# A change to a kernel

A Trainium2 kernel in raw Bass. Each change is traced through the code before it is run; then its result is given, and at the end why.

## The inputs

The reference program's inputs, by name, type and shape:

~~~text
L0_attn_x: float32 [8, 512, 128]
L0_attn_ln_g: float32 [128]
L0_attn_ln_b: float32 [128]
L0_attn_Wq: float32 [128, 128]
L0_attn_bq: float32 [128]
L0_attn_Wk: float32 [128, 128]
L0_attn_bk: float32 [128]
L0_attn_Wv: float32 [128, 128]
L0_attn_bv: float32 [128]
L0_attn_Wp: float32 [128, 128]
L0_attn_Wo: float32 [128, 128]
L0_attn_bo: float32 [128]
L0_attn_u_bias: float32 [16, 8]
L0_attn_v_bias: float32 [16, 8]
L0_ffn_rW: float32 [128, 8]
L0_ffn_rb: float32 [8]
L0_ffn_W1: float32 [8, 128, 512]
L0_ffn_b1: float32 [8, 512]
L0_ffn_W2: float32 [8, 512, 128]
L0_ffn_b2: float32 [8, 128]
L0_ffn_sW1: float32 [2, 128, 512]
L0_ffn_sb1: float32 [2, 512]
L0_ffn_sW2: float32 [2, 512, 128]
L0_ffn_sb2: float32 [2, 128]
L0_c: float32 [8, 128]
L0_wmod: float32 [128, 768]
L1_attn_Wq: float32 [128, 128]
L1_attn_Wk: float32 [128, 128]
L1_attn_Wv: float32 [128, 128]
L1_attn_Wo: float32 [128, 128]
L1_attn_lq1: float32 [8]
L1_attn_lk1: float32 [8]
L1_attn_lq2: float32 [8]
L1_attn_lk2: float32 [8]
L1_ffn_router_w: float32 [8, 128]
L1_ffn_router_b: float32 [8]
L1_ffn_w1: float32 [8, 128, 512]
L1_ffn_b1: float32 [8, 512]
L1_ffn_w2: float32 [8, 512, 128]
L1_ffn_b2: float32 [8, 128]
L1_ffn_gamma: float32 [128]
L1_ffn_beta: float32 [128]
L1_c: float32 [8, 128]
L1_wmod: float32 [128, 768]
~~~

## The kernel

This version passes the check below. Parts that the changes do not touch are left out, as marked.

~~~python
import math
from contextlib import ExitStack
import numpy as np
import concourse.bass as bass
from concourse import mybir
F32 = mybir.dt.float32
BF16 = mybir.dt.bfloat16
ALU = mybir.AluOpType
ACT = mybir.ActivationFunctionType
AX_X = mybir.AxisListType.X
P = 128
B = 8
S = 512
# ... lines 14 to 16 left out
GH = 4
# ... lines 18 to 20 left out
KC = PARTS * DH
KM = 64
# ... lines 23 to 26 left out
NE = 8
NSH = 2
HALF = S // 2
WIN = S + HALF
MAX_ROW = KM + KC
K_BUFS = 3
# ... lines 33 to 43 left out
def build(nc, a, out):
    with ExitStack() as ctx:
        def sb(name, shape, dt=F32, scope=ctx):
            return scope.enter_context(nc.sbuf_tensor(name, shape, dt))
        def sem(name):
            return ctx.enter_context(nc.semaphore(name))
# ... lines 50 to 68 left out
        identb = sb("identb", [P, P], BF16)
# ... lines 70 to 80 left out
        tab_hi = sb("tab_hi", [P, WIN], BF16)
# ... lines 82 to 85 left out
        rows = sb("rows", [1, P + NE])
# ... lines 87 to 94 left out
        ones_col = sb("ones_col", [P, 1])
# ... lines 96 to 121 left out
        S_DVE = ["eps", "ones", "bias_u", "bias_v", "bias_sh", "identb", "masks", "mask_main", "mask_up4", "tab_hi", "t1_lo", "t1_hi", "silu_1p", "silu_r", "silu",
# ... lines 123 to 136 left out
        const_loads = [(ident[:, :], a["c_ident"]), (masks_f[:, :], fixed["masks"]),
# ... lines 138 to 141 left out
                       (rows[:, :], a["rows"]), (wmod[:, :, :], a["wmod"]),
# ... lines 143 to 160 left out
        def setup_v(v):
            vec_e = nc.vector
            vec_e.memset(eps_col[:, :], EPS).then_inc(setup_dve, 1)
            vec_e.memset(ones_col[:, :], 1.0).then_inc(setup_dve, 1)
# ... lines 165 to 168 left out
            vec_e.tensor_copy(identb[:, :], ident[:, :]).then_inc(setup_dve, 1)
# ... lines 170 to 172 left out
            vec_e.tensor_copy(tab_hi[:, :], tab_f[:, :]).then_inc(setup_dve, 1)
            v.wait_ge(setup_dve, sat(S_DVE, "tab_hi"))
            vec_e.tensor_tensor(tx[0:KM], tab_f[0:KM], tab_hi[0:KM], ALU.subtract).then_inc(setup_dve, 1)
            vec_e.tensor_copy(tx[KM:P], tab_hi[KM:P]).then_inc(setup_dve, 1)
# ... lines 177 to 261 left out
        kx = [hsb(f"kx{i}", [P, GH, 2, HALF + 1], BF16) for i in range(K_BUFS)]
        qx = [hsb(f"qx{i}", [MAX_ROW + 1, 2, GH, S], BF16) for i in range(K_BUFS)]
        kt3 = [hsb(f"kt3_{i}", [MAX_ROW + 1, 3, GH, S], BF16) for i in range(K_BUFS)]
        qvs = [hsb(f"qvs{i}", [2 * KC, GH, S], BF16) for i in range(2)]
        wps = [hsb(f"wps{i}", [2 * KC, GH, 2 * P], BF16) for i in range(2)]
# ... lines 267 to 269 left out
        a_f32 = hsb("a_f32", [P, 2, 2, HALF + 1])
        a_hi, a_lo = hsb("a_hi", [P, 2, 2, HALF + 1], BF16), hsb("a_lo", [P, 2, 2, HALF + 1], BF16)
# ... lines 272 to 348 left out
        def split_part(queue, eng, i, src, parts, remainder, steps, tag, b):
# ... lines 350 to 352 left out
            eng.tensor_tensor(parts[i][:, :], src[:, :], ones_col[:, :].broadcast_to([P, S]), ALU.mult).then_inc(steps.sem, 1)
# ... lines 354 to 497 left out
        def proj_pool(g):
            def split_weights(e, count):
                ones = ones_col[:, :].broadcast_to([P, HID])
                at = slice(e, e + 1) if isinstance(e, int) else bass.ds(e, 1)
# ... lines 502 to 516 left out
        def proj_a(act):
            def values(b):
# ... lines 519 to 522 left out
                for t in range(NB):
                    last = nc.scalar.copy(vx[:, :, t, :, 0:DH],
                                          bank[3][:, t * P:(t + 1) * P].rearrange("p (g h d) -> p g h d", g=HG, h=GH))
                last.then_inc(p2_act.sem, 1)
            def edges(b):
                act.wait_ge(edge_stored.sem, edge_stored.at(16 * b))
                act.wait_ge(p2_pe.sem, p2_pe.at("edge", b))
                nc.scalar.copy(edge[:, 0:S - 1], bank[5][:, 0:S - 1]).then_inc(p2_act.sem, 1)
# ... lines 531 to 553 left out
        def proj_t(pe):
# ... lines 555 to 571 left out
            def project_v(b):
                pe.wait_ge(p2_act.sem, p2_act.at("v_x", b - 1))
                nc.tensor.matmul(bank[2][:, :], w0[:, 2 * P:3 * P], xn[:, :], start=True, stop=True).then_inc(p2_pe.sem, 1)
                for t in range(NB):
                    nc.tensor.matmul(bank[3][:, t * P:(t + 1) * P], xn[:, t * P:(t + 1) * P], w0[:, 3 * P:4 * P],
                                     start=True, stop=False)
                    mm = nc.tensor.matmul(bank[3][:, t * P:(t + 1) * P], ones_row[:, :], rows[:, 0:P],
# ... lines 579 to 598 left out
                if project_of is not None:
                    project_v(project_of)
                    edges(project_of)
            pe.wait_ge(p_init, 4)
            for t in range(PROJ_STAGES - 1):
                body(*elements(t, PROJ_STAGES))
            with pe.Fori(PROJ_STAGES - 1, B) as t:
                body(*elements(t, PROJ_STAGES))
            for t in range(B, B + PROJ_STAGES - 1):
                body(*elements(t, PROJ_STAGES))
        h0_rot_loaded = [Count(f"h0_rot_loaded{i}") for i in range(2)]
        h0_qk_loaded = [Count(f"h0_qk_loaded{i}") for i in range(K_BUFS)]
        h0_built = [Count(f"h0_built{i}") for i in range(K_BUFS)]
        h0_val_loaded = [Count(f"h0_val_loaded{i}") for i in range(2)]
        h0_neg_sent = Count("h0_neg_sent")
        h0_out_stored = Count("h0_out_stored")
        h0_rot_ready, h0_rot_used, h0_added = Count("h0_rot_ready"), Count("h0_rot_used"), Count("h0_added")
        h0_proj_ready, h0_proj_used = Count("h0_proj_ready"), Count("h0_proj_used")
        h0_split = Count("h0_split")
        h0_max_ready, h0_max_used, h0_padded = Count("h0_max_ready"), Count("h0_max_used"), Count("h0_padded")
        h0_turned, h0_negated = Count("h0_turned"), Count("h0_negated")
# ... lines 620 to 630 stand in the diff
        FRONT_AT = {x: i for i, x in enumerate(FRONT)}
        front_bank, exp_ring, out_bank0, extra_bank = bank[0:3], bank[3:6], bank[6], bank[7]
        RING = len(front_bank)
        def front_place(kind, off, u):
            return FRONT_AT[(kind, off, u)] % RING
        def earlier_tenant(at):
            if at >= RING:
                return at - RING, 0
            return max(q for q in range(len(FRONT)) if q % RING == at % RING), 1
        START = ([("rot", 0, u) for u in range(N_ROT)] + [("proj", 0, 0), ("proj", 0, 1)]
                 + [("rot", 1, u) for u in range(N_ROT)] + [("proj", 1, 0), ("proj", 1, 1)]
                 + [("max", 0, u) for u in range(N_MAX)] + [("turn", 0, 0)]
                 + [("rot", 2, u) for u in range(N_ROT)] + [("proj", 2, 0)])
        OFF = {("proj", 0): 3, ("proj", 1): 2}
        def at(queue, count, value):
            due = count.at(value)
            if isinstance(due, int):
                return due
            reg = queue.alloc_register()
            queue.reg_mov(reg, due)
            return queue.snap(reg)
# ... lines 652 to 675 left out
        def h0_next(k, off):
            return (k + off) % K_BUFS
        def h0_sp(sp):
            def load_rot(n, par):
                sp.wait_ge(h0_rot_ready.sem, h0_rot_ready.at(N_ROT * (n - 1)))
                sp.dma_start(qvs[par][0:KC].rearrange("k h n -> k (h n)"), one(qv_d, n)).then_inc(h0_rot_loaded[par].sem, 16)
                sp.dma_start(wps[par][0:KC].rearrange("k h n -> k (h n)"), one(ws_d, n % HG)).then_inc(h0_rot_loaded[par].sem, 16)
            def load_qk(n, k):
                sp.wait_ge(h0_exp_ready.sem, h0_exp_ready.at(N_EXP * (n - K_BUFS + 1)))
                sp.dma_start(qx[k][KM:KM + KC].rearrange("k x h n -> k x (h n)"),
                             one(qs_d, n).unsqueeze(1).broadcast_to([KC, 2, GH * S])).then_inc(h0_qk_loaded[k].sem, 16)
                sp.dma_start(kt3[k][KM:KM + KC].rearrange("k x h n -> k x (h n)"),
                             one(ks_d, n).unsqueeze(1).broadcast_to([KC, 3, GH * S])).then_inc(h0_qk_loaded[k].sem, 16)
            def load_val(n, par):
                sp.wait_ge(h0_pv_done.sem, h0_pv_done.at(NB * (n - 1)))
                sp.dma_start(val[par][:, :, :, :].rearrange("p t h d -> p (t h d)"), one(vx_d, n)).then_inc(h0_val_loaded[par].sem, 16)
            def assemble(n, k):
                sp.wait_ge(h0_split.sem, h0_split.at(4 * (n + 1)))
                sp.wait_ge(h0_exp_ready.sem, h0_exp_ready.at(N_EXP * (n - K_BUFS + 1)))
                for x in range(2):
                    hi, lo = a_hi[KM * x:KM * x + KM], a_lo[KM * x:KM * x + KM]
                    sp.dma_start(kx[k][0:KM, 2 * x:2 * x + 2].rearrange("r q f n -> r (q f n)"),
                                 hi.rearrange("r q f n -> r (q f n)")).then_inc(h0_built[k].sem, 16)
                    sp.dma_start(kx[k][KM:P, 2 * x:2 * x + 2].rearrange("r q f n -> r (q f n)"),
                                 lo.rearrange("r q f n -> r (q f n)")).then_inc(h0_built[k].sem, 16)
                    for up in range(2):
                        sp.dma_start(qx[k][0:KM, up, 2 * x:2 * x + 2].rearrange("r q (f n) -> r (q f) n", f=2),
                                     hi[:, :, :, up:up + HALF].rearrange("r q f n -> r (q f) n")).then_inc(h0_built[k].sem, 16)
            def send_max(n, k):
                sp.wait_ge(h0_negated.sem, h0_negated.at(n + 1))
                for h in range(GH):
                    sp.dma_start(qx[k][MAX_ROW:MAX_ROW + 1, :, h, :],
                                 neg_max[32 * h:32 * h + 1, :].unsqueeze(1).broadcast_to([1, 2, S])).then_inc(h0_neg_sent.sem, 16)
                sp.dma_start(one(nm_d, n), neg_max[0:P:32, :]).then_inc(h0_neg_sent.sem, 16)
            def store(n):
                sp.wait_ge(h0_copied.sem, h0_copied.at(n + 1))
                sp.dma_start(one(o_d, n).rearrange("r h n -> h r n"), out_sb[:, :]).then_inc(h0_out_stored.sem, 16)
            def group(g, k, par, first=False, ahead=4):
                if ahead >= 2:
                    load_qk(g + 2, h0_next(k, 2))
                if not first:
                    store(g - 1)
                if ahead >= 1:
                    load_val(g + 1, 1 - par)
                if ahead >= 2:
                    assemble(g + 2, h0_next(k, 2))
                if ahead >= 4:
# ... lines 723 to 739 stand in the diff
                for k in range(GROUP_LOOP):
                    group(GROUP_LOOP * r + k, k % K_BUFS, k % 2)
            for g in range(GROUP_LOOP * GROUP_ROUNDS, NG):
                group(g, g % K_BUFS, g % 2, ahead=min(4, NG - 1 - g))
            store(NG - 1)
            sp.wait_ge(h0_out_stored.sem, h0_out_stored.at(16 * NG))
            sp.wait_ge(h0_neg_sent.sem, h0_neg_sent.at(SENT * NG))
        def h0_t(pe):
            def rotate(g, off, par, times, h):
                n = g + off
                for x in range(2):
                    dst = front_free(pe, g, "rot", 3, 2 * h + x)
                    if h == 0 and x == 0:
                        pe.wait_ge(h0_rot_loaded[par].sem, h0_rot_loaded[par].at(32 * (times + 1)))
                    nc.tensor.matmul(dst[:, :], wps[par][:, HEADS[h], x * P:(x + 1) * P], qvs[par][:, HEADS[h], :],
                                     start=True, stop=True).then_inc(h0_rot_ready.sem, 1)
            def project(g, off, pair):
                n = g + off
                dst = front_free(pe, g, "proj", off, pair)
                pe.wait_ge(h0_added.sem, h0_added.at(GH * n + 2 * pair + 2))
                pe.wait_ge(h0_proj_used.sem, h0_proj_used.at(2 * n + pair))
                for x in range(2):
                    rows, src = slice(KM * x, KM * x + KM), a_full[:, 2 * pair + x]
                    for f in range(2):
                        mm = nc.tensor.matmul(dst[rows, f * HALF:(f + 1) * HALF], proj_w[:, f * KM:(f + 1) * KM],
                                         src[:, f * HALF:(f + 1) * HALF], start=(f == 0), stop=True, skip_group_check=True)
                if pair:
                    for x in range(2):
                        mm = nc.tensor.matmul(extra_bank[KM * x:KM * x + KM, 0:2], proj_w[:, 0:KM], a_full[:, x:GH:2, HALF],
                                              start=True, stop=True, skip_group_check=True)
                mm.then_inc(h0_proj_ready.sem, 1)
            def max_unit(g, k, times, u):
# ... lines 772 to 776 left out
                if ib < NB:
                    i0, w = ib * P, (ib + 1) * P
                    mm = nc.tensor.matmul(dst[:, 0:w], qx[k][0:MAX_ROW, 0, h, i0:w], kt3[k][0:MAX_ROW, LOW[ib // 2], h, 0:w],
                                          start=True, stop=True, skip_group_check=True)
                    if w < S:
                        mm = nc.tensor.matmul(dst[:, w:S], qx[k][0:MAX_ROW, 1, h, i0:w], kt3[k][0:MAX_ROW, UP[ib // 2], h, w:S],
                                              start=False, stop=True, skip_group_check=True)
                else:
                    for t in range(NB):
                        cols = slice(t * P, (t + 1) * P)
                        nc.tensor.matmul(dst[:, cols], qx[k][0:MAX_ROW, 1, h, cols], kt3[k][0:MAX_ROW, UP[t // 2], h, cols],
                                         start=(t == 0), stop=False, skip_group_check=True)
                    mm = nc.tensor.matmul(dst[:, :], identb[:, :], mask_up4[:, :], start=False, stop=True, skip_group_check=True)
                mm.then_inc(h0_max_ready.sem, 1)
            def turn(g):
# ... lines 792 to 794 left out
                for ib in range(NB):
                    mm = nc.tensor.matmul(dst[:, ib * P:(ib + 1) * P], max_pad[:, ib, :], identb[:, :], start=True, stop=True)
                mm.then_inc(h0_turned.sem, 1)
            def scores(dst, cols, k, h, j0, f, up, i_lo, i_hi, start, stop):
                c0 = j0 - HALF * f + (0 if up else S)
                a0, a1 = i_lo - HALF * f + up, i_hi - HALF * f + up
                nc.tensor.matmul(dst[:, cols], tx[:, c0:c0 + P], kx[k][:, h, f, a0:a1], start=start, stop=False,
                                 skip_group_check=True)
                return nc.tensor.matmul(dst[:, cols], kt3[k][0:MAX_ROW + 1, (UP if up else LOW)[f], h, j0:j0 + P],
                                        qx[k][0:MAX_ROW + 1, up, h, i_lo:i_hi], start=False, stop=stop, skip_group_check=True)
# ... lines 805 to 811 left out
            def exp_unit(g, k, jb, h):
# ... lines 813 to 815 left out
                pieces = [(f, 1, max(0, f * HALF), min(j0, f * HALF + HALF)) for f in range(2)]
                pieces += [(f, 0, max(j0, f * HALF), f * HALF + HALF) for f in range(2)]
                pieces = [x for x in pieces if x[2] < x[3]]
                for i, (f, up, i_lo, i_hi) in enumerate(pieces):
                    mm = scores(dst, slice(i_lo, i_hi), k, h, j0, f, up, i_lo, i_hi, start=(i == 0), stop=(i == len(pieces) - 1))
                mm.then_inc(h0_exp_ready.sem, 1)
            def exp_diag(g, k, jb):
                dst, j0 = exp_free(g, jb * (GH + 1) + GH), jb * P
                for h in range(GH):
                    mm = scores(dst, slice(h * P, (h + 1) * P), k, h, j0, jb // 2, 1, j0, j0 + P, start=(h == 0), stop=(h == GH - 1))
# ... lines 826 to 834 left out
                mm.then_inc(h0_pv_done.sem, 1)
            def period(g, k, par, k_times, par_times, first=False, ahead=4):
                k1_, t1_ = h0_next(k, 1), k_times + (k + 1) // K_BUFS
                for s in range(NB * GH):
                    if ahead >= 1 and s < N_MAX // 2:
                        for u in (2 * s, 2 * s + 1):
                            max_unit(g, k1_, t1_, u)
                    if s == 2 and ahead >= 2:
                        project(g, 2, 1)
                    if ahead >= 3 and s == 10:
                        rotate(g, 3, 1 - par, par_times + (par + 3) // 2, 0)
                    if ahead >= 1 and s == 11:
                        turn(g)
                    if ahead >= 3 and 11 <= s < 14:
                        rotate(g, 3, 1 - par, par_times + (par + 3) // 2, s - 10)
                    if s == 15 and ahead >= 3:
                        project(g, 3, 0)
                    exp_unit(g, k, s // GH, s % GH)
                    if s % GH == GH - 1:
                        exp_diag(g, k, s // GH)
                    if s == 3 and not first:
# ... lines 856 to 862 stand in the diff
                project(n - 3, 3, 0)
                if n == 0:
# ... lines 865 to 870 stand in the diff
            for g in range(GROUP_LOOP):
                period(g, g % K_BUFS, g % 2, g // K_BUFS, g // 2, first=(g == 0))
            with pe.Fori(1, GROUP_ROUNDS) as r:
                for j in range(GROUP_LOOP):
                    period(GROUP_LOOP * r + j, j % K_BUFS, j % 2, (GROUP_LOOP // K_BUFS) * r + j // K_BUFS,
                           (GROUP_LOOP // 2) * r + j // 2)
            for g in range(GROUP_LOOP * GROUP_ROUNDS, NG):
                period(g, g % K_BUFS, g % 2, g // K_BUFS, g // 2, ahead=min(4, NG - 1 - g))
            values(NG - 1, (NG - 1) % K_BUFS, (NG - 1) % 2, (NG - 1) // 2, NB - 1)
        def h0_v(v):
            ve = nc.vector
            def rotation(n, h):
                for x, (dst, table) in enumerate(((rot_c, rot_cos), (rot_s, rot_sin))):
                    if x == 0:
                        v.wait_ge(h0_added.sem, h0_added.at(GH * n + h - 1))
                    v.wait_ge(h0_rot_ready.sem, h0_rot_ready.at(N_ROT * n + 2 * h + x + 1))
                    ve.tensor_tensor(dst[h % 2][:, :], front_bank[front_place("rot", 3, 2 * h + x)][:, :], table[:, :],
                                     ALU.mult).then_inc(h0_rot_used.sem, 1)
            def maxima(n):
                for u in range(N_MAX):
# ... lines 891 to 894 left out
                    v.wait_ge(h0_init, H0_INIT)
# ... lines 896 to 899 left out
                                                ).then_inc(h0_max_used.sem, 1)
                    else:
                        ve.tensor_reduce(row_max_diag[:, h, :], src[:, :].rearrange("p (t j) -> p t j", t=NB), AX_X,
                                         ALU.max).then_inc(h0_max_used.sem, 1)
                v.wait_ge(h0_max_used.sem, h0_max_used.at(N_MAX * (n + 1)))
                v.wait_ge(h0_turned.sem, h0_turned.at(n))
                ve.tensor_tensor(max_pad[:, :, 0:P:32].rearrange("p t h -> p h t"), row_max[:, :, :], row_max_diag[:, :, :],
                                 ALU.max).then_inc(h0_padded.sem, 1)
            def negate(n):
                v.wait_ge(h0_turned.sem, h0_turned.at(n + 1))
                v.wait_ge(h0_neg_sent.sem, h0_neg_sent.at(SENT * n))
                ve.tensor_scalar(neg_max[:, :], front_bank[front_place("turn", 1, 0)][:, :], -1.0, None,
                                 ALU.mult).then_inc(h0_negated.sem, 1)
            def period(g, ahead=4):
                if ahead >= 1:
                    maxima(g + 1)
                if ahead >= 3:
                    rotation(g + 3, 0)
                if ahead >= 1:
                    negate(g + 1)
# ... lines 920 to 941 stand in the diff
                    rotation(n, h)
                if n == 1:
                    maxima(0)
                    negate(0)
            for g in range(GROUP_LOOP):
                period(g)
            with v.Fori(1, GROUP_ROUNDS) as r:
                for j in range(GROUP_LOOP):
                    period(GROUP_LOOP * r + j)
            for g in range(GROUP_LOOP * GROUP_ROUNDS, NG):
                period(g, ahead=min(4, NG - 1 - g))
        def h0_g(q):
            eng = nc.gpsimd
            def add(n, h):
                q.wait_ge(h0_rot_used.sem, h0_rot_used.at(N_ROT * n + 2 * h + 2))
                q.wait_ge(h0_proj_ready.sem, h0_proj_ready.at(2 * n))
                eng.tensor_tensor(a_full[:, h], rot_c[h % 2][:, :], rot_s[h % 2][:, :], ALU.add).then_inc(h0_added.sem, 1)
            def split_pair(n, k, times, pair):
                if pair == 0:
                    q.wait_ge(h0_built[k].sem, h0_built[k].at(BUILD * times))
                due = at(q, h0_proj_used, 2 * n + 2)
                q.wait_ge(h0_init, H0_INIT)
# ... lines 964 to 969 left out
            def cut(g, k, jb):
# ... lines 971 to 973 left out
                q.wait_ge(h0_init, H0_INIT)
# ... lines 975 to 980 left out
                q.wait_ge(h0_init, H0_INIT)
# ... lines 982 to 987 left out
            def period(g, k, k_times, first=False, ahead=4):
                if not first:
                    cut(g - 1, h0_next(k, 2), NB - 1)
                if ahead >= 2:
                    split_pair(g + 2, h0_next(k, 1), k_times + (k + 1) // K_BUFS + 1, 0)
                    split_pair(g + 2, h0_next(k, 1), k_times + (k + 1) // K_BUFS + 1, 1)
# ... lines 994 to 1003 left out
            q.wait_ge(h0_init, H0_INIT)
# ... lines 1005 to 1010 left out
            for g in range(GROUP_LOOP):
                period(g, g % K_BUFS, g // K_BUFS, first=(g == 0))
            with q.Fori(1, GROUP_ROUNDS) as r:
                for j in range(GROUP_LOOP):
                    period(GROUP_LOOP * r + j, j % K_BUFS, (GROUP_LOOP // K_BUFS) * r + j // K_BUFS)
            for g in range(GROUP_LOOP * GROUP_ROUNDS, NG):
                period(g, g % K_BUFS, g // K_BUFS, ahead=min(4, NG - 1 - g))
            cut(NG - 1, (NG - 1) % K_BUFS, NB - 1)
        def h0_a(act):
            def evict(g, off, pair):
# ... lines 1021 to 1024 left out
                last = nc.scalar.copy(a_f32[:, pair, :, 0:HALF], src[:, :].rearrange("p (f n) -> p f n", f=2))
                if pair:
                    last = nc.scalar.copy(a_f32[:, :, 0, HALF], extra_bank[:, 0:2])
                last.then_inc(h0_proj_used.sem, 1)
            def out(g):
                act.wait_ge(h0_pv_done.sem, h0_pv_done.at(NB * (g + 1)))
                act.wait_ge(h0_out_stored.sem, h0_out_stored.at(16 * g))
                nc.scalar.copy(out_sb[:, :], out_bank0[:, :]).then_inc(h0_copied.sem, 1)
            def period(g, k, first=False, ahead=4):
                for s in range(NB * GH):
                    jb, h = s // GH, s % GH
                    if s == 3 and ahead >= 2:
                        evict(g, 2, 1)
                    if s == 6 and not first:
                        out(g - 1)
                    if h == 0:
                        act.wait_ge(h0_pv_done.sem, h0_pv_done.at(NB * g + jb - 2))
                    act.wait_ge(h0_exp_ready.sem, h0_exp_ready.at(N_EXP * g + (GH + 1) * jb + h + 1))
                    nc.scalar.activation(prob[(k + jb) % 3][:, h, :], exp_ring[((GH + 1) * jb + h) % 3][:, :], ACT.Exp,
                                         scale=SCALE).then_inc(h0_exp_used.sem, 1)
                    if h == GH - 1:
                        act.wait_ge(h0_cut.sem, h0_cut.at(NB * g + jb))
                        act.wait_ge(h0_exp_ready.sem, h0_exp_ready.at(N_EXP * g + (GH + 1) * (jb + 1)))
                        nc.scalar.activation(prob_diag[:, :, :].rearrange("p h n -> p (h n)"),
                                             exp_ring[((GH + 1) * jb + GH) % 3][:, :], ACT.Exp,
# ... lines 1050 to 1060 stand in the diff
                for j in range(GROUP_LOOP):
                    period(GROUP_LOOP * r + j, j % K_BUFS)
            for g in range(GROUP_LOOP * GROUP_ROUNDS, NG):
                period(g, g % K_BUFS, ahead=min(4, NG - 1 - g))
            out(NG - 1)
        ffn_scope = ExitStack()
        def fsb(name, shape, dt=F32):
            return sb(name, shape, dt, ffn_scope)
        num, den = fsb("num", [P, S]), fsb("den", [P, S])
        negm = fsb("negm", [P, S], BF16)
        edge_in, v_next = fsb("edge_in", [P, S]), fsb("v_next", [P, S])
        new_max = fsb("new_max", [P, S])
        arg, wgt = fsb("arg", [P, 2, S]), fsb("wgt", [P, 2, S])
        head = fsb("head", [P, S])
        x1, x1_kept, x2 = fsb("x1", [P, S]), fsb("x1_kept", [P, S]), fsb("x2", [P, S])
        h_hi, h_lo = fsb("h_hi", [P, S], BF16), fsb("h_lo", [P, S], BF16)
        modn, mod_kept = fsb("modn", [P, 6]), fsb("mod_kept", [P, 6])
        logits = fsb("logits", [P, NB, NE])
        top = fsb("top", [P, NB])
        cmp_gt, cmp_eq = fsb("cmp_gt", [P, NB, NE, NE]), fsb("cmp_eq", [P, NB, NE, NE])
        rank, raw = fsb("rank", [P, NB, NE]), fsb("raw", [P, NB, NE])
# ... lines 1082 to 1125 left out
        def ffn_sp(sp):
            def loads(b):
# ... lines 1128 to 1131 left out
                for hg in range(HG):
                    sp.dma_start(negm[32 * hg:32 * hg + 32, :], groups(nm_d, b)[hg].unsqueeze(0).broadcast_to([DH, GH, S])
# ... lines 1134 to 1183 left out
        def ffn_v(v):
# ... lines 1185 to 1213 left out
            def router(b):
# ... lines 1215 to 1219 left out
                ve.tensor_tensor(raw[:, :, :], logits[:, :, :], top[:, :].unsqueeze(2).broadcast_to([P, NB, NE]),
                                 ALU.subtract).then_inc(f1_dve.sem, 1)
                other = logits[:, :, :].unsqueeze(2).broadcast_to([P, NB, NE, NE])
                this = logits[:, :, :].unsqueeze(3).broadcast_to([P, NB, NE, NE])
# ... lines 1224 to 1228 left out
                ve.tensor_tensor(eq_v, eq_v, tie_low[:, :].unsqueeze(1).broadcast_to([P, NB, NE * NE]),
# ... lines 1230 to 1244 left out
                ve.tensor_tensor(w_tok[:, :, :], w_tok[:, :, :], top[:, :].unsqueeze(2).broadcast_to([P, NB, NE]),
# ... lines 1246 to 1373 left out
        def ffn_a(act):
# ... lines 1375 to 1387 left out
            def values(b):
                act.wait_ge(f3_pe.sem, f3_pe.at("v_x", b))
                act.wait_ge(v1_stored.sem, v1_stored.at(16 * b))
                for t in range(NB):
                    src = bank[7][:, t * P:(t + 1) * P].rearrange("p (g h d) -> p g h d", g=HG, h=2)
                    for x in range(2):
                        last_copy = nc.scalar.copy(vx1[:, :, t, x:GH:2, 0:2 * DH], src)
# ... lines 1395 to 1423 left out
        def ffn_t(pe):
            def up(b, i):
                for c in range(HC):
                    pe.wait_ge(gelu_done.sem, gelu_done.at(NX * HC * b + HC * i + c - 3))
                    w = slice(c * P, (c + 1) * P)
# ... lines 1429 to 1455 left out
            def router(b):
                pe.wait_ge(f1_dve.sem, f1_dve.at("c_mod", b))
                for t in range(NB):
                    nc.tensor.matmul(bank[6][:, t * NE:(t + 1) * NE], ht[:, t * P:(t + 1) * P], router_w[:, :],
                                     start=True, stop=False)
                    mm = nc.tensor.matmul(bank[6][:, t * NE:(t + 1) * NE], ones_row[:, :], rows[:, P:P + NE],
# ... lines 1462 to 1517 left out
                if ahead is not None:
                    turn_weights(ahead)
            def last(b):
                mean_d(b)
                ln1.var(pe, "d", b, f3_act, f3_pe)
                project_q(b)
                project_k(b)
                project_v(b)
            three_stages(pe, stage1, last, both)
        H1_BUFS = 4
        EXP_BANKS = 4
        MAX_BANKS = 3
        KP = 2 * KC
        h1_scope = ExitStack()
        q_h1 = [sb(f"q_h1{i}", [KP + GH, GH, S], BF16, h1_scope) for i in range(H1_BUFS)]
        k_h1 = [sb(f"k_h1{i}", [KP + GH, GH, S], BF16, h1_scope) for i in range(H1_BUFS)]
        val_h1 = [sb(f"val_h1{i}", [P, NB, GH, 32], F32, h1_scope) for i in range(H1_BUFS)]
        prob_h1 = [sb(f"prob_h1{i}", [P, GH, S - i * P], F32, h1_scope) for i in range(NB)]
        junk_h1 = [sb(f"junk_h1{i}", [P, S], BF16, h1_scope) for i in range(MAX_BANKS)]
        row_max1 = sb("row_max1", [P, GH, NB], F32, h1_scope)
        max_pad1 = sb("max_pad1", [P, NB, P], BF16, h1_scope)
# ... lines 1539 to 1546 stand in the diff
        h1_padded = Count("h1_padded")
        h1_turned = Count("h1_turned")
        h1_negated = Count("h1_negated")
        h1_neg_max = Count("h1_neg_max")
        h1_exp_ready = Count("h1_exp_ready")
        h1_exp_used = Count("h1_exp_used")
        h1_pv_done = Count("h1_pv_done")
        h1_copied = Count("h1_copied")
        h1_stored = Count("h1_stored")
        UNITS = NB * GH
        exp_ring1, max_ring1 = bank[0:4], bank[4:7]
        turn_bank1 = max_ring1[UNITS % MAX_BANKS]
        def due_at(queue, count, value):
            due = count.at(value)
            if isinstance(due, int):
                return due
            reg = queue.alloc_register()
            queue.reg_mov(reg, due)
            return queue.snap(reg)
        def following(g, k, r):
            if isinstance(g, int) and g + 1 >= NG:
# ... lines 1568 to 1586 stand in the diff
            for k in range(H1_BUFS):
                group(NG - H1_BUFS + k, k, NG // H1_BUFS - 1)
            sp.wait_ge(h1_stored.sem, h1_stored.at(16 * NG))
        def h1_t(pe):
            def max_unit(n, k, r, m):
                h, ib = m // NB, m % NB
                dst = max_ring1[m % MAX_BANKS]
                if m == 0:
                    pe.wait_ge(h1_loaded[k].sem, h1_loaded[k].at(48 * (r + 1)))
                if m == 1:
                    pe.wait_ge(h1_negated.sem, h1_negated.at(n))
                else:
                    pe.wait_ge(h1_max_used.sem, h1_max_used.at(UNITS * n + (m - 2 if m > 2 else -m // 2)))
                i0, w = ib * P, (ib + 1) * P
                nc.tensor.matmul(dst[:, 0:w], q_h1[k][0:KP, h, i0:w], k_h1[k][0:KP, h, 0:w], start=True, stop=True
                                 ).then_inc(h1_max_ready.sem, 1)
            def turn_maxima(n):
                pe.wait_ge(h1_padded.sem, h1_padded.at(n + 1))
                for ib in range(NB):
                    mm = nc.tensor.matmul(turn_bank1[:, ib * P:(ib + 1) * P], max_pad1[:, ib, :], identb[:, :],
                                          start=True, stop=True)
                mm.then_inc(h1_turned.sem, 1)
            def exp_unit(g, k, u):
# ... lines 1610 to 1614 left out
                nc.tensor.matmul(dst[:, j0:S], k_h1[k][:, h, j0:j0 + P], q_h1[k][:, h, j0:S], start=True, stop=False,
                                 skip_group_check=True)
                nc.tensor.matmul(dst[:, j0:j0 + P], identb[:, :], mask_t_low, start=False, stop=True,
                                 skip_group_check=True).then_inc(h1_exp_ready.sem, 1)
            def values(g, k, jb):
                pe.wait_ge(h1_exp_used.sem, h1_exp_used.at(UNITS * g + GH * (jb + 1)))
                if jb == 0:
                    pe.wait_ge(h1_copied.sem, h1_copied.at(g))
                j0 = jb * P
                for h in range(GH):
                    mm = nc.tensor.matmul(out_bank[32 * h:32 * h + 32, j0:S], val_h1[k][:, jb, h, :],
                                          prob_h1[jb][:, h, :], start=(jb == 0), stop=(jb == NB - 1),
                                          skip_group_check=True)
                mm.then_inc(h1_pv_done.sem, 1)
            def group(g, k, r, first=False):
                ahead = following(g, k, r)
                m = 0
                for s in range(UNITS):
                    if ahead is not None:
                        for _ in range(min(2 - s % 2, UNITS - m)):
                            max_unit(*ahead, m)
                            m += 1
                    exp_unit(g, k, s)
                    if s == 2 and not first:
                        values(g - 1, (k - 1) % H1_BUFS, NB - 1)
                    if s % GH == 2 and s > GH:
# ... lines 1641 to 1650 stand in the diff
                for k in range(H1_BUFS):
                    group(H1_BUFS * r + k, k, r)
            r = NG // H1_BUFS - 1
            for k in range(H1_BUFS):
                group(H1_BUFS * r + k, k, r)
            values(NG - 1, H1_BUFS - 1, NB - 1)
        def h1_v(v):
            ve = nc.vector
            def row_maxima(n, h):
                for ib in range(NB):
                    m = h * NB + ib
                    w, src = (ib + 1) * P, max_ring1[m % MAX_BANKS]
                    due = due_at(v, h1_max_ready, UNITS * n + m + 1)
                    v.wait_ge(h1_init, H1_INIT)
                    v.wait_ge(h1_max_ready.sem, due)
                    ve.tensor_tensor_reduce(out=junk_h1[m % MAX_BANKS][:, 0:w], in0=src[:, 0:w], in1=mask_main[:, NB - 1, S - w:S],
                                            scale=1.0, scalar=-3.0e38, op0=ALU.add, op1=ALU.max,
                                            accum_out=row_max1[:, h, ib:ib + 1]).then_inc(h1_max_used.sem, 1)
            def negatives(n, k):
                v.wait_ge(h1_max_used.sem, h1_max_used.at(UNITS * (n + 1)))
                ve.tensor_copy(max_pad1[:, :, KP:KP + GH].rearrange("p t h -> p h t"), row_max1[:, :, :]).then_inc(h1_padded.sem, 1)
                v.wait_ge(h1_turned.sem, h1_turned.at(n + 1))
                v.wait_ge(h1_neg_max.sem, h1_neg_max.at(n))
                ve.tensor_scalar(neg_max1[KP:KP + GH, :], turn_bank1[KP:KP + GH, :], -1.0, None,
                                 ALU.mult).then_inc(h1_negated.sem, 1)
                v.wait_ge(h1_negated.sem, h1_negated.at(n + 1))
                v.wait_ge(h1_exp_ready.sem, h1_exp_ready.at(UNITS * (n - 1) + 1))
                ve.tensor_copy(q_h1[k][KP:KP + GH, :, :], neg_max1[KP:KP + GH, :].unsqueeze(1).broadcast_to([GH, GH, S])
                               ).then_inc(h1_neg_max.sem, 1)
            def group(g, k, r, first=False):
                ahead = following(g, k, r)
                if ahead is not None:
                    row_maxima(ahead[0], 0)
                if ahead is not None:
# ... lines 1685 to 1699 stand in the diff
            for k in range(H1_BUFS):
                group(k, k, 0, first=(k == 0))
            with v.Fori(1, NG // H1_BUFS - 1) as r:
                for k in range(H1_BUFS):
                    group(H1_BUFS * r + k, k, r)
# ... lines 1705 to 1710 stand in the diff
                act.wait_ge(h1_stored.sem, h1_stored.at(16 * g))
                nc.scalar.copy(out_sb1[:, :], out_bank[:, :]).then_inc(h1_copied.sem, 1)
            def group(g, first=False):
                for u in range(UNITS):
                    jb, h = u // GH, u % GH
                    if u == 6 and not first:
                        sums(g - 1)
                    if h == 0:
                        act.wait_ge(h1_pv_done.sem, h1_pv_done.at(NB * (g - 1) + jb + 1))
                    act.wait_ge(h1_exp_ready.sem, h1_exp_ready.at(UNITS * g + u + 1))
                    nc.scalar.activation(prob_h1[jb][:, h, :], exp_ring1[u % EXP_BANKS][:, jb * P:S], ACT.Exp,
                                         scale=SCALE).then_inc(h1_exp_used.sem, 1)
            group(0, first=True)
            with act.Fori(1, NG) as g:
                group(g)
            sums(NG - 1)
        tail_scope = ExitStack()
        def tsb(name, shape, dt=F32):
            return sb(name, shape, dt, tail_scope)
        num2, den2 = [tsb(f"num2_{i}", [P, S]) for i in range(2)], [tsb(f"den2_{i}", [P, S]) for i in range(2)]
        rec2 = [tsb(f"rec2_{i}", [P, S]) for i in range(2)]
# ... lines 1732 to 1882 left out
        def tail_a(act):
# ... lines 1884 to 1887 left out
            def output(b):
                act.wait_ge(t5_pe.sem, t5_pe.at("out", b))
                act.wait_ge(out_done.sem, out_done.at(16 * b))
                nc.scalar.copy(out_tok[:, :, :].rearrange("p t d -> p (t d)"), bank[5][:, :]).then_inc(t5_act.sem, 1)
# ... lines 1892 to 2007 left out
        @block.vector
        def _(v):
            setup_v(v)
            barrier(v, 0)
            proj_v(v)
            barrier(v, 1)
            h0_v(v)
            barrier(v, 2)
            ffn_v(v)
            barrier(v, 3)
            h1_v(v)
            barrier(v, 4)
            tail_v(v)
        @block.gpsimd
        def _(g):
            setup_g(g)
            barrier(g, 0)
            proj_pool(g)
            barrier(g, 1)
            h0_g(g)
# ... lines 2028 to 2033 stand in the diff
            setup_a(act)
            barrier(act, 0)
            proj_a(act)
            barrier(act, 1)
            h0_a(act)
            barrier(act, 2)
            ffn_a(act)
            barrier(act, 3)
            h1_a(act)
            barrier(act, 4)
            tail_a(act)
def span_constants():
    f32 = np.float32
    freq = np.exp(np.arange(0, D, 2) * (-math.log(10000.0) / D))
    angle = (np.arange(WIN)[:, None] * freq).T
    pe = np.empty((P, WIN))
    pe[0::2], pe[1::2] = np.sin(angle), np.cos(angle)
    span = np.linalg.svd(pe)[0][:, :KM]
    tab = span.T @ pe
    step = np.zeros((P, P))
    even, odd = np.arange(0, P, 2), np.arange(1, P, 2)
    step[even, even] = step[odd, odd] = np.cos(HALF * freq)
    step[even, odd], step[odd, even] = np.sin(HALF * freq), -np.sin(HALF * freq)
# ... lines 2057 to 2094 left out
def lay_out(t):
# ... lines 2096 to 2110 left out
    return {
# ... lines 2112 to 2117 left out
        "rows": np.concatenate([t["L0_attn_bv"], t["L0_ffn_rb"]])[None, :],
# ... lines 2119 to 2138 left out
~~~

## The check

Each version is built for the chip and then run in the instruction-level simulator with its race detector on. The run must end, and the outputs must be finite and agree with the reference within bounds. A version can fail by a data race, a semaphore race, a deadlock, NaN or inf, wrong values, a read of memory that it has not written, or a refusal by the build. The simulator fills memory that was never written with NaN and refuses most reads of bytes that still belong to an earlier tile.

## Change 1, to the kernel above

~~~diff
--- before.py
+++ after.py
@@ -620,11 +620,12 @@
         h0_exp_ready, h0_exp_used = Count("h0_exp_ready"), Count("h0_exp_used")
         h0_cleared, h0_cut, h0_pv_done, h0_copied = Count("h0_cleared"), Count("h0_cut"), Count("h0_pv_done"), Count("h0_copied")
         h0_init = sem("h0_init")
+        h0_rows, h0_ones = sem("h0_rows"), sem("h0_ones")
         N_MAX, N_ROT, N_EXP = GH * (NB + 1), 2 * GH, NB * (GH + 1)
         BUILD = 16 * 8
         SENT = 16 * (GH + 1)
         HEADS = (0, 2, 1, 3)
-        H0_INIT = 10 + 5 * K_BUFS
+        H0_INIT = 2 + 4
         FRONT = ([("max", 1, u) for u in range(6)] + [("proj", 2, 1)] + [("max", 1, u) for u in range(6, N_MAX)]
                  + [("rot", 3, 0), ("rot", 3, 1), ("turn", 1, 0)] + [("rot", 3, u) for u in range(2, N_ROT)]
                  + [("proj", 3, 0)])
@@ -723,17 +724,21 @@
                     load_rot(g + 4, par)
                 if ahead >= 1:
                     send_max(g + 1, h0_next(k, 1))
-            sp.wait_ge(h0_init, H0_INIT)
+            sp.wait_ge(h0_rows, 4)
             load_rot(0, 0)
+            sp.wait_ge(h0_rows, 8)
             load_rot(1, 1)
-            for n in range(2):
-                load_qk(n, n)
+            sp.wait_ge(h0_ones, 1)
+            load_qk(0, 0)
             load_val(0, 0)
             load_rot(2, 0)
             assemble(0, 0)
             load_rot(3, 1)
+            sp.wait_ge(h0_ones, 2)
+            load_qk(1, 1)
             assemble(1, 1)
             send_max(0, 0)
+            sp.wait_ge(h0_ones, 3)
             for g in range(GROUP_LOOP):
                 group(g, g % K_BUFS, g % 2, first=(g == 0))
             with sp.Fori(1, GROUP_ROUNDS) as r:
@@ -856,7 +861,6 @@
                         values(g - 1, h0_next(k, 2), 1 - par, par_times if par == 1 else par_times - 1, NB - 1)
                     if s % GH == 3 and s > GH:
                         values(g, k, par, par_times, s // GH - 1)
-            pe.wait_ge(h0_init, H0_INIT)
             for n in range(3):
                 for h in range(GH):
                     rotate(n - 3, 3, n % 2, n // 2, h)
@@ -865,6 +869,7 @@
                     project(-2, 2, 1)
                 if n == 1:
                     project(-1, 2, 1)
+                    pe.wait_ge(h0_init, H0_INIT)
                     for u in range(N_MAX):
                         max_unit(-1, 0, 0, u)
                     turn(-1)
@@ -920,22 +925,21 @@
                 if ahead >= 3:
                     for h in range(1, GH):
                         rotation(g + 3, h)
+            def clear_rows(i):
+                for rows in (slice(32, 64), slice(64, 96)):
+                    ve.memset(qvs[i][rows], 0.0).then_inc(h0_rows, 1)
+                    ve.memset(wps[i][rows], 0.0).then_inc(h0_rows, 1)
+            clear_rows(0)
+            clear_rows(1)
             ve.memset(max_pad[:, :, :], 0.0).then_inc(h0_init, 1)
             ve.memset(a_f32[:, :, :, :], 0.0).then_inc(h0_init, 1)
-            for i in range(2):
-                ve.memset(qvs[i][32:64], 0.0).then_inc(h0_init, 1)
-                ve.memset(qvs[i][64:96], 0.0).then_inc(h0_init, 1)
-                ve.memset(wps[i][32:64], 0.0).then_inc(h0_init, 1)
-                ve.memset(wps[i][64:96], 0.0).then_inc(h0_init, 1)
-            for i in range(K_BUFS):
-                for x in range(2):
-                    ve.tensor_copy(kt3[i][0:KM, x], tab_hi[0:KM, x * HALF:x * HALF + S].unsqueeze(1).broadcast_to([KM, GH, S])
-                                   ).then_inc(h0_init, 1)
-                ve.tensor_copy(kt3[i][0:KM, 2, :, 0:HALF], tab_hi[0:KM, S:S + HALF].unsqueeze(1).broadcast_to([KM, GH, HALF])
+            for x in range(2):
+                ve.tensor_copy(kt3[0][0:KM, x], tab_hi[0:KM, x * HALF:x * HALF + S].unsqueeze(1).broadcast_to([KM, GH, S])
                                ).then_inc(h0_init, 1)
-                ve.tensor_copy(kt3[i][0:KM, 2, :, HALF:S], tab_hi[0:KM, 0:HALF].unsqueeze(1).broadcast_to([KM, GH, HALF])
-                               ).then_inc(h0_init, 1)
-                ve.memset(kt3[i][96:MAX_ROW + 1], 1.0).then_inc(h0_init, 1)
+            ve.tensor_copy(kt3[0][0:KM, 2, :, 0:HALF], tab_hi[0:KM, S:S + HALF].unsqueeze(1).broadcast_to([KM, GH, HALF])
+                           ).then_inc(h0_init, 1)
+            ve.tensor_copy(kt3[0][0:KM, 2, :, HALF:S], tab_hi[0:KM, 0:HALF].unsqueeze(1).broadcast_to([KM, GH, HALF])
+                           ).then_inc(h0_init, 1)
             v.wait_ge(h0_init, H0_INIT)
             for n in range(3):
                 for h in range(GH):
@@ -1050,11 +1054,22 @@
                                              scale=SCALE).then_inc(h0_exp_used.sem, 1)
                 if ahead >= 3:
                     evict(g, 3, 0)
+            def ones_rows(i):
+                return nc.scalar.copy(kt3[i][96:MAX_ROW + 1].rearrange("p x h n -> p (x h n)"),
+                                      ones_col[96:MAX_ROW + 1, :].broadcast_to([MAX_ROW + 1 - 96, 3 * GH * S]))
+            def tables(i):
+                for x in range(2):
+                    nc.scalar.copy(kt3[i][0:KM, x], tab_hi[0:KM, x * HALF:x * HALF + S].unsqueeze(1).broadcast_to([KM, GH, S]))
+                nc.scalar.copy(kt3[i][0:KM, 2, :, 0:HALF], tab_hi[0:KM, S:S + HALF].unsqueeze(1).broadcast_to([KM, GH, HALF]))
+                nc.scalar.copy(kt3[i][0:KM, 2, :, HALF:S], tab_hi[0:KM, 0:HALF].unsqueeze(1).broadcast_to([KM, GH, HALF]))
+            ones_rows(0).then_inc(h0_ones, 1)
             act.wait_ge(h0_init, H0_INIT)
             for n in range(3):
                 evict(n - 3, 3, 0)
                 if n < 2:
                     evict(n - 2, 2, 1)
+                    tables(n + 1)
+                    ones_rows(n + 1).then_inc(h0_ones, 1)
             for g in range(GROUP_LOOP):
                 period(g, g % K_BUFS, first=(g == 0))
             with act.Fori(1, GROUP_ROUNDS) as r:
@@ -1539,8 +1554,8 @@
         neg_max1 = sb("neg_max1", [KP + GH, S], BF16, h1_scope)
         out_sb1 = sb("out_sb1", [P, S], F32, h1_scope)
         h1_scope.close()
-        h1_init = sem("h1_init")
-        H1_INIT = 1 + H1_BUFS * (2 + GH)
+        h1_init, h1_k_cleared, h1_marks = sem("h1_init"), sem("h1_k_cleared"), sem("h1_marks")
+        H1_INIT = 1 + H1_BUFS
         h1_loaded = [Count(f"h1_loaded{i}") for i in range(H1_BUFS)]
         h1_max_ready = Count("h1_max_ready")
         h1_max_used = Count("h1_max_used")
@@ -1568,19 +1583,23 @@
                 return None
             return g + 1, (k + 1) % H1_BUFS, r + (k + 1) // H1_BUFS
         def h1_sp(sp):
-            def load(g, k):
+            def load_qk(g, k):
                 for dst, src in ((q_h1, qs1_d), (k_h1, ks1_d)):
                     sp.dma_start(dst[k][0:KC].rearrange("k h n -> k (h n)"), one(src, g)).then_inc(h1_loaded[k].sem, 16)
+            def load_val(g, k):
                 sp.dma_start(val_h1[k][:, :, :, :].rearrange("p t h d -> p (t h d)"), one(vx1_d, g)).then_inc(h1_loaded[k].sem, 16)
             def group(g, k, r):
                 sp.wait_ge(h1_copied.sem, h1_copied.at(g + 1))
                 sp.dma_start(one(o1_d, g), out_sb1[:, :]).then_inc(h1_stored.sem, 16)
                 if not isinstance(g, int):
                     sp.wait_ge(h1_pv_done.sem, h1_pv_done.at(NB * (g + 1)))
-                    load(g + H1_BUFS, k)
-            sp.wait_ge(h1_init, H1_INIT)
+                    load_qk(g + H1_BUFS, k)
+                    load_val(g + H1_BUFS, k)
             for k in range(H1_BUFS):
-                load(k, k)
+                sp.wait_ge(h1_init, k + 1)
+                sp.wait_ge(h1_k_cleared, k + 1)
+                load_qk(k, k)
+                load_val(k, k)
             with sp.Fori(0, NG // H1_BUFS - 1) as r:
                 for k in range(H1_BUFS):
                     group(H1_BUFS * r + k, k, r)
@@ -1641,10 +1660,10 @@
                         values(g, k, s // GH - 1)
                     if s == 11 and ahead is not None:
                         turn_maxima(ahead[0])
-            pe.wait_ge(h1_init, H1_INIT)
             for m in range(UNITS):
                 max_unit(0, 0, 0, m)
             turn_maxima(0)
+            pe.wait_ge(h1_marks, GH * H1_BUFS)
             for k in range(H1_BUFS):
                 group(k, k, 0, first=(k == 0))
             with pe.Fori(1, NG // H1_BUFS - 1) as r:
@@ -1685,15 +1704,9 @@
                     for h in range(1, GH):
                         row_maxima(ahead[0], h)
                     negatives(ahead[0], ahead[1])
-            ve.memset(max_pad1[:, :, :], 0.0).then_inc(h1_init, 1)
             for k in range(H1_BUFS):
                 ve.memset(q_h1[k][:, :, :], 0.0).then_inc(h1_init, 1)
-                ve.memset(k_h1[k][:, :, :], 0.0).then_inc(h1_init, 1)
-            v.wait_ge(h1_init, 1 + 2 * H1_BUFS)
-            for k in range(H1_BUFS):
-                for h in range(GH):
-                    ve.tensor_copy(k_h1[k][KP:KP + GH, h, :],
-                                   identb[KP:KP + GH, KP + h:KP + h + 1].broadcast_to([GH, S])).then_inc(h1_init, 1)
+            ve.memset(max_pad1[:, :, :], 0.0).then_inc(h1_init, 1)
             for h in range(GH):
                 row_maxima(0, h)
             negatives(0, 0)
@@ -1705,6 +1718,16 @@
             r = NG // H1_BUFS - 1
             for k in range(H1_BUFS):
                 group(H1_BUFS * r + k, k, r)
+        def h1_g(q):
+            for k in range(H1_BUFS):
+                nc.gpsimd.memset(k_h1[k][:, :, :], 0.0).then_inc(h1_k_cleared, 1)
+            q.wait_ge(h1_k_cleared, H1_BUFS)
+            for k in range(H1_BUFS):
+                for h in range(GH):
+                    if k + h:
+                        q.wait_ge(h1_marks, GH * k + h)
+                    nc.gpsimd.tensor_copy(k_h1[k][KP:KP + GH, h, :],
+                                          identb[KP:KP + GH, KP + h:KP + h + 1].broadcast_to([GH, S])).then_inc(h1_marks, 1)
         def h1_a(act):
             def sums(g):
                 act.wait_ge(h1_pv_done.sem, h1_pv_done.at(NB * (g + 1)))
@@ -2028,6 +2051,7 @@
             barrier(g, 2)
             ffn_pool(g)
             barrier(g, 3)
+            h1_g(g)
             barrier(g, 4)
         @block.scalar
         def _(act):
~~~

### Trace

1. The hunks, in order.
 - h0 semaphores: new `h0_rows`, `h0_ones`; `H0_INIT` goes from 10 + 15 = 25 to 6.
 - h0_sp: the wait on `h0_init` is replaced by waits on `h0_rows` 4 and 8 and `h0_ones` 1, 2, 3; `load_qk(1, 1)` moves after `assemble(0, 0)`.
 - h0_t: the leading wait on `h0_init` moves to n == 1, before `max_unit(-1, 0, 0, u)`.
 - h0_v: qvs/wps row clears go first, on `h0_rows`; only `kt3[0]` tables stay on vector.
 - h0_a: scalar writes ones rows of all three kt3 and tables of kt3[1], kt3[2].
 - h1: new `h1_k_cleared`, `h1_marks`; `H1_INIT` = 1 + 4 = 5; loads split; tensor engine waits `h1_marks` 16 after the first maxima; vector loses the k_h1 work; new `h1_g` on gpsimd, called before barrier 4.

2. Counts for h0. `clear_rows(0)` gives 4 increments on `h0_rows`, `clear_rows(1)` gives 8. `h0_init`: max_pad, a_f32, two tables for x, two half tables = 6 = `H0_INIT`. Hidden gpsimd lines 1005 to 1010 follow `q.wait_ge(h0_init, H0_INIT)`, and every printed user only waits. The old 25 was 2 + 8 + 3·5 = 25, all on vector, so nothing else increments it.

3. Rows of qvs/wps. KC = PARTS·DH; PARTS is not printed. The `load_rot` DMA writes qvs rows 0:KC; clears cover 32 to 96; 2·KC must be 96 or so with KC 48, or KC = 32 and 2·KC = 64. `kt3[i][96:MAX_ROW + 1]` with MAX_ROW = 64 + KC must contain partition 96, so KC is at least 32. qvs[i][64:96] requires 2·KC at least 96, so KC = 48, MAX_ROW = 112. Clears 32:96 then overlap load rows 32:48, so the loads must follow: `sp.wait_ge(h0_rows, 4)` precedes `load_rot(0, 0)`, `8` precedes `load_rot(1, 1)`. The vector queue increments in order, so 4 means set 0. Tensor reads qvs after `h0_rot_loaded` reaches 32, which the loads reach only after the clears. Closed.

4. kt3[0]: rows 0:64 from vector, rows 96:113 ones from scalar, rows 64:112 from the `load_qk` DMA. Overlap is rows 96:112, ones then DMA. `sp.wait_ge(h0_ones, 1)` precedes `load_qk(0, 0)`. Closed. qx[0][64:112] is written by that DMA with no earlier writer in this stage other than old-phase data behind barrier 1.

5. Does scalar's `ones_rows(0)` read a valid source? `ones_col` is set in setup, [P, 1] F32, and broadcast to [17, 6144]; the destination is [17, 3·4·512] = [17, 6144]. Start partition 96 is a quadrant boundary. SBUF free limit of 64K holds. Legal.

6. Tensor engine for kt3[0]: max_unit(-1, 0, 0, u) reads `kt3[0][0:112]`, `qx[0][0:112]`. `pe.wait_ge(h0_init, 6)` orders the vector tables. Rows 64:112 and the ones come through `h0_qk_loaded[0]`, whose wait lies in left-out lines 772 to 776, untouched; that DMA follows `h0_ones` 1. Does it also wait for h0_built? The same left-out lines serve. Row 112 is read only by `scores` in exp_unit; it was written by ones_rows(0) before h0_ones 1, hence before the load. Closed.

7. kt3[1] and kt3[2]: scalar runs, at n = 0, evict(-3, 3, 0), evict(-2, 2, 1), `tables(1)`, then `ones_rows(1)` increments `h0_ones` to 2; at n = 1, evict(-2..), evict(-1..), tables(2), ones_rows(2) to 3. Question: does the increment on ones_rows(1) cover the tables copies before it on the same engine? The scalar queue is described as strict FIFO, with the increment firing at instruction completion, so the earlier copies have completed in order. The kernel leans on the same property in `evict` (`last.then_inc` after two copies) and `values` in proj_a, where only the last of four copies increments. Then `sp.wait_ge(h0_ones, 2)` precedes `load_qk(1, 1)`, whose h0_qk_loaded[1] the tensor engine awaits before reading kt3[1]: order is transitive. kt3[2] likewise: `sp.wait_ge(h0_ones, 3)` precedes group 0, which issues `load_qk(2, 2)`. Closed.

8. Is every read of kt3[1] behind h0_qk_loaded[1]? max_unit(0, 1, ...) runs in period 0 and precedes exp units of group 1; its waits take `times`, passed for this. The left-out lines hold it, as in the earlier arrangement where the DMA-written rows were also needed.

9. Deadlock over the h0 start. SP: load_rot(0,0), load_rot(1,1), h0_ones 1 (scalar first instruction, no wait), load_qk(0,0), load_val(0,0), load_rot(2, 0): waits h0_rot_ready N_ROT·1 = 8, tensor rotate of n = 0, which has no h0_init wait of its own on tensor. assemble(0, 0): waits h0_split 4; needs gpsimd split after evict 0 pairs. load_rot(3, 1): waits rot_ready 16, rotate of n = 1. `sp.wait_ge(h0_ones, 2)`: scalar needs evict(-3, 3, 0) and evict(-2, 2, 1) at n = 0, i.e. project(-3) and project(-2, 2, 1), which tensor issues at n = 0 before anything in n = 1. So tables(1) come. Scalar then continues to evict n = 1.
 Vector at n = 1 after rotations: maxima(0), negate(0). Tensor at n = 1: rotate(1), project(-2,3,0), project(-1,2,1), h0_init, max units of 0, turn. max units wait on h0_qk_loaded[0] and h0_built[0] from assemble(0, 0), issued before the new h0_ones 2 wait. send_max(0,0) after assemble(1,1): assemble(1,1) needs h0_split 8, from evict at n = 1, from project(-1,2,1), before the max units. No cycle. h0_ones 3 needs evict n = 1, same source. Tensor n = 2: rotate needs qvs[0] by load_rot(2,0), issued earlier; front bank reuse needs vector's maxima(0), which run. SP needs nothing of n = 2 to leave the prologue. Period 0 on scalar starts after evict n = 2. Closed.

10. Removed tensor wait: rotate for n = 0 reads loaded buffers only; project reads `a_full`, written by gpsimd. Gpsimd `add(n, h)` writes a_full with rot_c; no h0_init use. a_f32: memset by vector, then scalar evict writes; `act.wait_ge(h0_init, 6)` stands. Gpsimd waits likewise. max_pad's memset precedes vector's own maxima by its wait.

11. Vector memsets here wait on no SP load; vector waits h0_init 6, its own. Vector's first increments on `h0_rows` race nobody. qx row 112 by send_max; fine.

12. h1 loads. `h1_init` order: q_h1[0..3] give 1..4, max_pad1 gives 5. `sp.wait_ge(h1_init, k + 1)` thus means q_h1[k] cleared; `h1_k_cleared` k + 1 means k_h1[k] cleared if gpsimd memsets complete in order. The Trainium skill says the eight Q7 cores do not barrier each other, but the increment fires when all eight complete; increment k + 1 follows all k + 1 if each core is FIFO, which the skill calls per-Q7 strict FIFO. Loads write rows 0:48. Closed.

13. Marks: h1_g copies into rows KP:KP+4 = 96:100 of k_h1 after `h1_k_cleared` 4, from identb[96:100]; disjoint from DMA rows 0:48. Both are SBUF, BF16; start 96 is aligned. Rows 48:96 are zeroed? KP = 2·KC = 96, and loads write 0:KC only; both q and k rows 48:96 stay zero. Unless another load is meant for them; the old `load` was the same two. Each copy waits for the previous, total 16 = GH·H1_BUFS.

14. Tensor: maxima for group 0 read rows 0:96 of q_h1[0], k_h1[0], after h1_loaded[0] 48, which follows both clears. Marks not read. Does max_unit's wait `h1_negated.at(0)` matter? Trivial. turn_maxima(0) reads max_pad1 after h1_padded, after vector's copy, which needs the memset: row_maxima waits `h1_init` 5. Then `h1_marks` 16 before exp units, which read all rows. max_unit of group 1 also later. q_h1[0] rows 96:100 come from negatives on vector; all of q_h1 was cleared before by vector itself with waits on h1_init. Closed. exp_unit's lines 1610 to 1614 presumably await h1_neg_max, untouched.

15. Stale memory: k_h1 is memset by gpsimd right after barrier 3, in place of vector after the same barrier; ffn scope buffers sharing those bytes are quiet on both sides if the barrier spans engines and DMAs as before. The gpsimd barrier 4 follows h1_g. SBUF growth is nil. The semaphore count rises by four; the total cannot be formed.

16. The riskiest access is tensor's read of `kt3[1]` tables written by scalar; it is closed by `ones_rows(n + 1).then_inc(h0_ones, 1)`, `sp.wait_ge(h0_ones, 2)` before `load_qk(1, 1)`, and the tensor engine's wait on that load. No step found a fault; the residue is left-out waits and the semaphore total. The forecast is a pass.

Verdict before the run: it passes the check (chance of passing: 80 in 100).

### Result

The version passed the check. It also gave the right result on a Trainium2 chip.

## Why change 1 passed

A near version failed with a data race:

~~~text
RaceCondition: Serialization hazard (Pool instruction with Q7 core 6 writing SBUF partitions 96-111 then Pool instruction with Q7 core 0 writing SBUF partitions 96-111): the earlier instruction is Pool instruction #927 and engine Pool is only synchronized with Pool instructions through #924 when the current instruction issues; two Q7 cores both reading, or both writing, the same 16 SBUF partitions at the same time can corrupt data and hang the Pool engine (seen on trn2 hardware). Make the Pool engine wait for the earlier instruction's completion before it issues the current one.
Earlier instruction:
[cut]
~~~

From that version to this one:

~~~diff
--- before.py
+++ after.py
@@ -1722,7 +1722,9 @@
             for k in range(H1_BUFS):
                 nc.gpsimd.memset(k_h1[k][:, :, :], 0.0).then_inc(h1_k_cleared, 1)
+            q.wait_ge(h1_k_cleared, H1_BUFS)
             for k in range(H1_BUFS):
-                q.wait_ge(h1_k_cleared, k + 1)
                 for h in range(GH):
+                    if k + h:
+                        q.wait_ge(h1_marks, GH * k + h)
                     nc.gpsimd.tensor_copy(k_h1[k][KP:KP + GH, h, :],
                                           identb[KP:KP + GH, KP + h:KP + h + 1].broadcast_to([GH, S])).then_inc(h1_marks, 1)
~~~

The weakest place is the new `h1_g`. Its memsets cover `k_h1[k][:, :, :]` from partition 0, so core 6 has partitions 96-111. Its copies start at `KP`, and Pool cores count from the operand's start partition, so core 0 writes there. The rule, stated by the message, concerns partitions, not bytes: two Q7 cores writing the same 16 partitions at once can corrupt data and hang the Pool engine. Different tensors do not help.

`q.wait_ge(h1_k_cleared, H1_BUFS)` holds the first copy until all four memsets have completed.

The near version waited `k + 1` inside the loop. Before the first copy that is 1, so only the first memset is covered. The message fits: Pool is synchronized through #924 while #927 is outstanding. Likely these are the first and fourth memsets, and the current instruction is the first copy, into `k_h1[0]`; the instruction texts are cut. The order per buffer was right, but the other buffers' memsets could still be running.

The added `h1_marks` waits serialize the copies. All copies start at `KP`, so core 0 does them all; whether those waits are needed was not run separately.

Elsewhere each new early start keeps its own wait: `h0_rows` for the rotation loads, `h0_ones` for each `kt3` buffer, `h1_init` and `h1_k_cleared` before each buffer's first load. The version also ran correctly on the chip.

The trace in hindsight. The forecast was right. One detail of step 6 is false: row 112 is not read only in `exp_unit`, because `exp_diag` calls `scores` too; the order argued there holds for both. Step 13 named the two waits in which the versions differ, `h1_k_cleared` 4 and the copy chain up to 16. But steps 12 and 13 closed `h1_g` on FIFO order per core and on alignment ("start 96 is aligned"), not on the core-6 and core-0 overlap in partitions 96-111. Step 16 named `kt3[1]` as the riskiest access, though the near version broke in `h1_g`.

Step 3's "so KC = 48" rested on a lower bound only; the message's 96-111, which core 0 of the copy covers, fits `KP` = 96. Steps 6, 8 and 14 ("presumably") leaned on left-out waits, and step 15 on barrier code and a semaphore total not printed; the passing run settles these for this version.

To carry over. When work moves to the Pool engine as instructions whose operands start at different partitions, map each one's Q7 cores from its own start partition. Check that a completion wait or an explicit drain covers every earlier Pool instruction in which another Q7 core reads the same 16 partitions that this one reads, or writes the same 16 that this one writes, including those on other tensors.
